# A change to a kernel

A Trainium2 kernel in Tile for eight cores. Each change is traced through the code before it is run; then its result is given, and at the end why.

## The reference

~~~python
import numpy as np
import jax
import jax.numpy as jnp
def _softmax(x, axis=-1):
    return jax.nn.softmax(x, axis=axis)
def _gelu(x):
    return jax.nn.gelu(x, approximate=True)
def _silu(x):
    return jax.nn.silu(x)
def _sigmoid(x):
    return jax.nn.sigmoid(x)
def _layernorm(x, axis=-1, eps=1e-05):
    m = jnp.mean(x, axis=axis, keepdims=True)
    v = jnp.var(x, axis=axis, keepdims=True)
    return (x - m) / jnp.sqrt(v + eps)
def _scatter_add(tgt, idx, src, axis=0):
    return tgt.at[idx].add(src)
def _segment_sum(src, seg, n):
    return jax.ops.segment_sum(src, seg, n)
kernel_name = 'mk_rec_standalone_d1_rec_r8_3d0e9f'
def setup_float32(seed: int=0):
    np.random.seed(seed)
    _w = jnp.asarray
    def _rec_inputs():
        import jax
        import jax.numpy as jnp
        _rk = jax.random.key(0)
        r_inputs = -0.000520686 + 1.00062 * jax.random.normal(jax.random.fold_in(_rk, 1), (512, 256), jnp.float32)
        return r_inputs
    r_inputs = _rec_inputs()
    def _L0_rec_setup():
        import jax, jax.numpy as jnp
        import numpy as np
        NUM_FIELDS = 32
        EMBED_DIM = 64
        CIN_UNITS = [128, 128, 128]
        BATCH = 1024
        key = jax.random.key(0)
        ks = jax.random.split(key, 9)
        inputs = jax.random.normal(ks[0], (BATCH, NUM_FIELDS * EMBED_DIM), dtype=jnp.float32)
        W1 = jax.random.normal(ks[1], (CIN_UNITS[0], NUM_FIELDS * NUM_FIELDS), dtype=jnp.float32) * 0.02
        b1 = jax.random.normal(ks[2], (CIN_UNITS[0],), dtype=jnp.float32) * 0.02
        W2 = jax.random.normal(ks[3], (CIN_UNITS[1], NUM_FIELDS * CIN_UNITS[0]), dtype=jnp.float32) * 0.02
        b2 = jax.random.normal(ks[4], (CIN_UNITS[1],), dtype=jnp.float32) * 0.02
        W3 = jax.random.normal(ks[5], (CIN_UNITS[2], NUM_FIELDS * CIN_UNITS[1]), dtype=jnp.float32) * 0.02
        b3 = jax.random.normal(ks[6], (CIN_UNITS[2],), dtype=jnp.float32) * 0.02
        fc_W = jax.random.normal(ks[7], (1, sum(CIN_UNITS)), dtype=jnp.float32) * 0.02
        fc_b = jax.random.normal(ks[8], (1,), dtype=jnp.float32) * 0.02
        return {'inputs': inputs, 'W1': W1, 'b1': b1, 'W2': W2, 'b2': b2, 'W3': W3, 'b3': b3, 'fc_W': fc_W, 'fc_b': fc_b}
    _L0_rec_all = _L0_rec_setup()
    _L0_rec_in = {k: v for k, v in _L0_rec_all.items() if k in ('W1', 'b1', 'W2', 'b2', 'W3', 'b3', 'fc_W', 'fc_b')}
    del _L0_rec_all
    return {'r_inputs': r_inputs, 'L0_rec_W1': _L0_rec_in['W1'], 'L0_rec_b1': _L0_rec_in['b1'], 'L0_rec_W2': _L0_rec_in['W2'], 'L0_rec_b2': _L0_rec_in['b2'], 'L0_rec_W3': _L0_rec_in['W3'], 'L0_rec_b3': _L0_rec_in['b3'], 'L0_rec_fc_W': _L0_rec_in['fc_W'], 'L0_rec_fc_b': _L0_rec_in['fc_b']}
def reference_float32(r_inputs, L0_rec_W1, L0_rec_b1, L0_rec_W2, L0_rec_b2, L0_rec_W3, L0_rec_b3, L0_rec_fc_W, L0_rec_fc_b):
    import jax
    import jax.numpy as jnp
    def _L0_rec_ref(inputs, W1, b1, W2, b2, W3, b3, fc_W, fc_b):
        import jax, jax.numpy as jnp
        import numpy as np
        NUM_FIELDS = 32
        EMBED_DIM = 64
        CIN_UNITS = [128, 128, 128]
        BATCH = 1024
        X0 = inputs.reshape(-1, NUM_FIELDS, EMBED_DIM)
        Xi = X0
        pools = []
        for W, b in ((W1, b1), (W2, b2), (W3, b3)):
            out_ch = W.shape[0]
            m = Xi.shape[1]
            Wr = W.reshape(out_ch, NUM_FIELDS, m)
            Xi = jnp.einsum('bhd,bmd,ohm->bod', X0, Xi, Wr) + b[None, :, None]
            pools.append(Xi.sum(axis=-1))
        concat = jnp.concatenate(pools, axis=-1)
        return concat @ fc_W.T + fc_b
    y = _L0_rec_ref(r_inputs, L0_rec_W1, L0_rec_b1, L0_rec_W2, L0_rec_b2, L0_rec_W3, L0_rec_b3, L0_rec_fc_W, L0_rec_fc_b)
    return y
_drawn_inputs = setup_float32
def setup_float32(seed=0):
    import zlib
    import numpy as np
    out = dict(_drawn_inputs(seed))
    spreads = {}
    factors = {}
    for name, (base, spread) in spreads.items():
        noise = np.random.default_rng([zlib.crc32(name.encode()), seed]).standard_normal(out[name].shape)
        drawn = base * np.exp(spread * noise) if base else spread * noise
        out[name] = jnp.asarray(drawn.astype(out[name].dtype))
    for name, factor in factors.items():
        out[name] = (out[name] * factor).astype(out[name].dtype)
    return out
def setup_inputs():
    return {k: jnp.asarray(v).astype(jnp.bfloat16) for k, v in setup_float32(0).items()}
def reference(**inputs):
    out = reference_float32(**{k: v.astype(jnp.float32) for k, v in inputs.items()})
    return jax.tree.map(lambda v: v.astype(jnp.bfloat16), out)
~~~

## The kernel

This version passes the check below.

~~~python
import struct
from concourse import bass, mybir
from concourse.ap import AP
BF = mybir.dt.bfloat16
F32 = mybir.dt.float32
ALU = mybir.AluOpType
ACTF = mybir.ActivationFunctionType
ENG = mybir.EngineType
GROUPS = [list(range(8))]
ONE_PAIR = struct.unpack("f", struct.pack("I", 0x3F803F80))[0]
def input_shard_spec():
    m = ("core_a", "core_b", "hbm")
    return {
        "r_inputs": (m, None),
        "L0_rec_W1": (m, None),
        "L0_rec_b1": (m,),
        "L0_rec_W2": (None, m),
        "L0_rec_W3": (None, m),
    }
def window(view, start, dims):
    return AP(view.tensor, view.offset + start, [list(view.ap[0])] + [list(d) for d in dims])
def kernel(tc, ins, outs):
    nc = tc.nc
    x, w1, w2, w3 = (ins[k] for k in ("r_inputs", "L0_rec_W1", "L0_rec_W2", "L0_rec_W3"))
    fcw, fcb = ins["L0_rec_fc_W"], ins["L0_rec_fc_b"]
    b1, b2, b3 = ins["L0_rec_b1"], ins["L0_rec_b2"], ins["L0_rec_b3"]
    with (
        tc.sbuf_pool(name="sb", bufs=1) as sb,
        tc.psum_pool(name="psA", bufs=5) as psA,
        tc.psum_pool(name="ps", bufs=1) as ps,
        nc.allow_non_contiguous_dma(reason="small vectors"),
        tc.manual_schedule(engines={ENG.PE, ENG.DVE, ENG.Activation, ENG.SP, ENG.Pool}),
    ):
        w3s = sb.tile([128, 4, 128], BF, name="w3s")
        w2s = sb.tile([128, 4, 128], BF, name="w2s")
        w1r = sb.tile([16, 1536], BF, name="w1r")
        w1u = sb.tile([16, 1056], BF, name="w1u")
        X0e = sb.tile([128, 512], BF, name="X0e")
        XD = sb.tile([128, 512], BF, name="XD")
        B = sb.tile([128, 512], BF, name="B")
        ones = sb.tile([128, 128], BF, name="ones")
        idh = sb.tile([128, 2, 32], BF, name="idh")
        idq = sb.tile([128, 64], BF, name="idq")
        E = sb.tile([128, 4, 4, 32], BF, name="E")
        ws = sb.tile([16, 17, 32], BF, name="ws")
        fcc = sb.tile([128, 3], BF, name="fcc")
        b2c = sb.tile([128, 1], BF, name="b2c")
        b3c = sb.tile([128, 1], BF, name="b3c")
        LB = sb.tile([128, 129], BF, name="LB")
        dm = sb.tile([128, 512], BF, name="dm")
        x1 = sb.tile([128, 4, 129], F32, name="x1")
        sel = sb.tile([128, 2], F32, name="sel")
        v3m = sb.tile([128, 4], BF, name="v3m")
        v3r = sb.tile([128, 35], BF, name="v3r")
        v3t = sb.tile([128, 2, 8, 4], BF, name="v3t")
        w1m = sb.tile([128, 5, 16], BF, name="w1m")
        w1t = sb.tile([128, 8, 5, 16], BF, name="w1t")
        cm = sb.tile([128, 128], BF, name="cm")
        clm = sb.tile([128, 128], BF, name="clm")
        Cf = sb.tile([128, 4, 128], BF, name="Cf")
        Cb = sb.tile([128, 4, 128], BF, name="Cb")
        cs = [sb.tile([128, 2, 128], BF, name=f"cs{k}") for k in range(2)]
        fcbb = sb.tile([2, 1], BF, name="fcbb")
        fcbf = sb.tile([2, 1], F32, name="fcbf")
        ym = sb.tile([2, 4], BF, name="ym")
        ya = sb.tile([2, 8, 4], BF, name="ya")
        ysum = sb.tile([128, 4], F32, name="ysum")
        junk = sb.tile([128, 4, 129], BF, name="junk")
        pid = nc.vector.partition_id()
        xv = x.rearrange("(b h4) (hh d) -> (h4 hh) b d", b=8, hh=4)
        nc.gpsimd.dma_start(out=fcc[:], in_=fcw.rearrange("a (j p) -> p (a j)", p=128))
        nc.sync.dma_start(out=X0e[0:32, :].rearrange("p (b d) -> p b d", b=8), in_=xv)
        nc.sync.dma_start(out=w1r[:, 0:1024], in_=w1[:, :])
        nc.sync.dma_start(out=w1u[:, 0:1024], in_=w1[:, :])
        nc.sync.dma_start(out=w1r[:, 1024:1536], in_=w1[:, 0:512])
        nc.sync.dma_start(out=w3s[:].rearrange("p a b -> p (a b)"), in_=w3[:, :])
        nc.sync.dma_start(out=w2s[:].rearrange("p a b -> p (a b)"), in_=w2[:, :])
        nc.vector.memset(ones[:].bitcast(F32), ONE_PAIR)
        nc.vector.memset(dm[:], 0.0)
        nc.gpsimd.affine_select(out=idh[:], in_=ones[:, 0:64].rearrange("p (u j) -> p u j", u=2),
                                pattern=[[0, 2], [-1, 32]], compare_op=ALU.is_equal,
                                fill=0.0, base=0, channel_multiplier=1)
        nc.gpsimd.memset(XD[:].bitcast(F32), ONE_PAIR)
        nc.vector.memset(LB[:], 0.0)
        nc.scalar.activation(junk[0:1, 0, 0:1], dm[0:1, 0:1], ACTF.Copy)
        nc.vector.memset(w1m[:], 0.0)
        idf = idh[:].rearrange("p u j -> p (u j)")
        nc.vector.tensor_copy(E[:].rearrange("p t q h -> p (t q) h"), window(idf, 1, [[1, 16], [1, 32]]))
        nc.scalar.activation(X0e[32:64, :].rearrange("p (a b) -> p a b", a=4),
                             ones[32:64].unsqueeze(1).to_broadcast([32, 4, 128]), ACTF.Copy)
        nc.vector.memset(X0e[64:128, :].bitcast(F32), ONE_PAIR)
        nc.sync.dma_start(out=w1m[32:33, 4, :], in_=b1.rearrange("(a p) -> a p", a=1))
        nc.sync.dma_start(out=LB[32:33, 0:128], in_=fcw[0:1, 0:128])
        nc.sync.dma_start(out=b2c[:], in_=b2.rearrange("(p a) -> p a", a=1))
        nc.sync.dma_start(out=b3c[:], in_=b3.rearrange("(p a) -> p a", a=1))
        nc.sync.dma_start(out=fcbb[:], in_=fcb.rearrange("(p a) -> p a", a=1).to_broadcast([2, 1]))
        nc.vector.memset(x1[:, :, 128:129], 1.0)
        nc.vector.memset(sel[:], 0.0)
        nc.vector.memset(sel[0:64, 0:1], 1.0)
        nc.vector.memset(sel[64:128, 1:2], 1.0)
        x1ps = ps.tile([128, 4, 128], F32, name="x1ps")
        x1all = x1ps[:].rearrange("p a b -> p (a b)")
        misc = ps.tile([128, 192], F32, name="misc")
        cps = ps.tile([128, 256], F32, name="cps")
        def keep_busy(n):
            for _ in range(n):
                nc.tensor.matmul(x1ps[:, 0], dm[:, 0:128], dm[:, 0:128], start=False, stop=False)
        with tc.collective(replica_groups=GROUPS, sems=6,
                           shared_outs=[v3t[:], w1t[:], Cf[:], Cb[:], LB[0:32, 0:128], ya[:]]) as cc:
            sv, sw, sc, sd, sl, sy = cc.sems
            XX = [sb.tile([128, 512], BF, name=f"xx{t}") for t in range(4)]
            def pick(k):
                A = psA.tile([128, 512], F32, name="A")
                nc.tensor.matmul(A[:], E[:, k].rearrange("p q h -> p (q h)"), X0e[:], start=True, stop=True)
                return A
            for _ in range(2):
                nc.tensor.matmul(x1ps[:, 0], dm[:, 0:128], dm[:, 0:128], start=True, stop=True)
            for k in range(3):
                nc.tensor.matmul(x1all, dm[:, 0:128], dm[:], start=True, stop=k < 2)
            A0 = pick(0)
            nc.vector.tensor_copy(B[0:32, :], X0e[0:32, :])
            nc.vector.tensor_copy(B[32:64, :], X0e[0:32, :])
            nc.scalar.activation(B[64:96, :], X0e[0:32, :], ACTF.Copy)
            nc.gpsimd.tensor_copy(B[96:128, :], X0e[0:32, :])
            nc.gpsimd.tensor_copy(XD[0:32, :], X0e[0:32, :])
            def rows(v, r):
                return v[:, 32 * r:32 * r + 512].rearrange("m (a b) -> m a b", b=32)[:, :, 0:16]
            nc.vector.tensor_copy(rows(w1u, 17), rows(w1r, 16))
            nc.vector.tensor_add(ws[:, 1:16], window(w1u[:], 1, [[1, 15], [33, 32]]),
                                 window(w1r[:], 32, [[32, 15], [33, 32]]))
            nc.gpsimd.tensor_copy(ws[:, 0:17:16], window(w1u[:], 0, [[16, 2], [33, 32]]))
            for i in range(4):
                nc.tensor.matmul(misc[:, i:i + 1], w3s[:, i, :], fcc[:, 2:3], start=True, stop=True)
            nc.scalar.activation(v3m[:], misc[:, 0:4], ACTF.Copy)
            iv = sum(cc.remote_dma_broadcast_einops(v3t[:, u], v3m[:], remote_sem=sv, repeat="R p f -> S p R f")
                     for u in range(2))
            cc.wait_inc(sv, iv, acquire=[v3t[:]])
            nc.gpsimd.tensor_mul(XD[96:128, :], X0e[0:32, :], X0e[0:32, :])
            for q in range(4):
                nc.gpsimd.tensor_copy(idq[32 * q:32 * q + 32, :], idf[0:32, :])
            V3 = v3t[:, 0].rearrange("p r f -> p (r f)")
            V3w = v3t[:].rearrange("p u r f -> p (u r f)")
            A1, A2 = pick(1), pick(2)
            Wp = psA.tile([128, 5, 16], F32, name="A")
            I16 = idh[0:16, 0, 0:16]
            wsf = ws[:].rearrange("m s h -> m (s h)")
            for t in range(4):
                nc.tensor.matmul(Wp[:, t], wsf[:, 128 * t + 32:128 * t + 160], I16, start=True, stop=True)
            nc.tensor.matmul(Wp[96:128, 4], wsf[:, 0:32], I16, start=True, stop=True, tile_position=(0, 96))
            nc.scalar.activation(w1m[:, 0:4], Wp[:, 0:4], ACTF.Copy)
            nc.scalar.activation(w1m[96:128, 4], Wp[96:128, 4], ACTF.Copy)
            iw = cc.remote_dma_broadcast_einops(w1t[:].rearrange("p r t m -> p r (t m)"),
                                                w1m[:].rearrange("p t m -> p (t m)"),
                                                remote_sem=sw, repeat="R p f -> S p R f")
            cc.wait_inc(sw, iw, acquire=[w1t[:]])
            nc.vector.tensor_mul(XX[0][:], A0[:], B[:])
            nc.vector.tensor_copy(v3r[:], V3w[:, bass.ds(pid * 4 + 1, 35)])
            nc.vector.tensor_mul(XX[1][:], A1[:], B[:])
            nc.vector.tensor_mul(XX[2][:], A2[:], B[:])
            for i in range(4):
                nc.tensor.matmul(cps[32 * i:32 * i + 32, 0:128], v3r[:, i:i + 32], w2s[:, i, :],
                                 start=True, stop=True, tile_position=(0, 32 * i))
            nc.scalar.activation(cm[:], cps[:, 0:128], ACTF.Copy)
            for sem, X, w in ((sd, Cb, 16), (sc, Cf, 0)):
                ic = sum(cc.remote_dma_broadcast_einops(X[i:128:4], cm[32 * i + w:32 * i + w + 16], remote_sem=sem,
                                                        repeat="R (T q) m -> S (q R) T m", sizes={"q": 4})
                         for i in range(4))
                cc.wait_inc(sem, ic, acquire=[X[:]])
            A3 = pick(3)
            a3 = sb.tile([128, 512], BF, name="a3")
            for i in range(4):
                nc.tensor.matmul(misc[32 * i:32 * i + 32, 64:192], fcc[:, 1:2].to_broadcast([128, 32]), w2s[:, i, :],
                                 start=True, stop=True, tile_position=(0, 32 * i))
            nc.tensor.matmul(misc[0:32, 8:9], V3, b2c[:], start=True, stop=True)
            nc.tensor.matmul(misc[32:33, 8:9], fcc[:, 1:2], b2c[:], start=True, stop=False)
            nc.tensor.matmul(misc[32:33, 8:9], fcc[:, 2:3], b3c[:], start=False, stop=True)
            nc.scalar.activation(clm[:], misc[:, 64:192], ACTF.Copy)
            il = cc.remote_dma_broadcast_einops(LB[0:32, 0:128], clm[0:128:32], remote_sem=sl,
                                                repeat="R h m -> S (R h) m")
            cc.wait_inc(sl, il, acquire=[LB[0:32, 0:128]])
            nc.scalar.activation(LB[0:33, 128:129], misc[0:33, 8:9], ACTF.Copy)
            nc.scalar.activation(a3[:], A3[:], ACTF.Copy)
            nc.vector.tensor_mul(XX[3][:], a3[:], B[:])
            keep_busy(6)
            blk = [slice(128 * k, 128 * k + 128) for k in range(4)]
            for t in (0, 1, 2, 4, 3):
                for k in range(4):
                    nc.tensor.matmul(x1ps[:, k].rearrange("p (r m) -> p r m", r=8), (XX[t] if t < 4 else XD)[:, blk[k]],
                                     w1t[:, :, t], start=False, stop=t == 3 and k == 3)
            nc.scalar.activation(x1[:, :, 0:128], x1ps[:], ACTF.Copy)
            csp = [cps, psA.tile([128, 256], F32, name="A")]
            for t in range(4):
                for q in (2, 1, 0, 3):
                    s = 4 * t + q + 1
                    tp, qp = divmod(15 - s, 4) if s < 16 else (3, 3)
                    lhs = idq[32 * qp:32 * qp + 32, s:s + 32] if s < 16 else dm[96:128, 0:32]
                    nc.tensor.matmul(csp[t // 2][32 * q:32 * q + 32, 128 * (t % 2):128 * (t % 2) + 128], lhs,
                                     Cb[32 * qp:32 * qp + 32, tp], start=True, stop=True,
                                     tile_position=(32 * qp, 32 * q))
            nc.gpsimd.tensor_copy(LB[96:128, 0:128], Cb[96:128, 3])
            for k in range(2):
                nc.vector.tensor_add(cs[k][:].rearrange("p t m -> p (t m)"), csp[k][:],
                                     Cf[:, 2 * k:2 * k + 2].rearrange("p t m -> p (t m)"))
            nc.vector.tensor_copy(fcbf[:], fcbb[:])
            dps = [psA.tile([128, 129], F32, name="A") for _ in range(4)]
            for k in range(4):
                nc.tensor.matmul(dps[k][:], XD[:, blk[k]], LB[:, 0:129], start=True, stop=False)
            for t in range(2):
                for k in range(4):
                    nc.tensor.matmul(dps[k][:, 0:128], XX[t][:, blk[k]], cs[0][:, t], start=False, stop=False)
            for k in range(4):
                for t in range(2):
                    nc.tensor.matmul(dps[k][:, 0:128], XX[2 + t][:, blk[k]], cs[1][:, t], start=False, stop=t == 1)
                nc.vector.scalar_tensor_tensor(junk[:, k], dps[k][:], 1.0, x1[:, k], ALU.mult, ALU.mult,
                                               accum_out=ysum[:, k:k + 1])
            nc.tensor.matmul(misc[0:2, 32:36], sel[:], ysum[:], start=True, stop=True)
            nc.vector.tensor_scalar(ym[:], misc[0:2, 32:36], fcbf[:], None, ALU.add)
            iy = cc.remote_dma_broadcast_einops(ya[:], ym[:], remote_sem=sy, repeat="R p f -> S p R f")
            cc.wait_inc(sy, iy, acquire=[ya[:]])
        nc.sync.dma_start(out=outs[0].rearrange("(r k i) a -> i (r k a)", r=8, k=4),
                          in_=ya[:].rearrange("p r k -> p (r k)"))
~~~

## The check

Each version is built for the chip and then run in the instruction-level simulator with its race detector on. The run must end, and the outputs must be finite and agree with the reference within bounds. A version can fail by a data race, a semaphore race, a deadlock, NaN or inf, wrong values, a read of memory that it has not written, or a refusal by the build. The simulator fills memory that was never written with NaN and refuses most reads of bytes that still belong to an earlier tile. Tile gives a tile its slot at its first write; tiles of one tag take their slots in the order in which the code first writes them, while other ready work may be reordered; a deadlock over slots is found when the kernel is built.

## Change 1, to the kernel above

~~~diff
--- before.py
+++ after.py
@@ -40,8 +40,9 @@
         B = sb.tile([128, 512], BF, name="B")
         ones = sb.tile([128, 128], BF, name="ones")
         idh = sb.tile([128, 2, 32], BF, name="idh")
-        idq = sb.tile([128, 64], BF, name="idq")
-        E = sb.tile([128, 4, 4, 32], BF, name="E")
+        idw = sb.tile([128, 2, 128], BF, name="idw")
+        P = sb.tile([128, 4, 32, 4], BF, name="P")
+        E = sb.tile([128, 5, 32, 4], BF, name="E")
         ws = sb.tile([16, 17, 32], BF, name="ws")
         fcc = sb.tile([128, 3], BF, name="fcc")
         b2c = sb.tile([128, 1], BF, name="b2c")
@@ -51,12 +52,13 @@
         x1 = sb.tile([128, 4, 129], F32, name="x1")
         sel = sb.tile([128, 2], F32, name="sel")
         v3m = sb.tile([128, 4], BF, name="v3m")
-        v3r = sb.tile([128, 35], BF, name="v3r")
+        v3r = sb.tile([128, 4, 4, 4, 2], BF, name="v3r")
+        v3d = sb.tile([128, 4], BF, name="v3d")
         v3t = sb.tile([128, 2, 8, 4], BF, name="v3t")
         w1m = sb.tile([128, 5, 16], BF, name="w1m")
         w1t = sb.tile([128, 8, 5, 16], BF, name="w1t")
         cm = sb.tile([128, 128], BF, name="cm")
-        clm = sb.tile([128, 128], BF, name="clm")
+        clm = sb.tile([128, 2, 128], BF, name="clm")
         Cf = sb.tile([128, 4, 128], BF, name="Cf")
         Cb = sb.tile([128, 4, 128], BF, name="Cb")
         cs = [sb.tile([128, 2, 128], BF, name=f"cs{k}") for k in range(2)]
@@ -69,11 +71,11 @@
         pid = nc.vector.partition_id()
         xv = x.rearrange("(b h4) (hh d) -> (h4 hh) b d", b=8, hh=4)
         nc.gpsimd.dma_start(out=fcc[:], in_=fcw.rearrange("a (j p) -> p (a j)", p=128))
+        nc.scalar.dma_start(out=w1r[:, 0:1024], in_=w1[:, :])
+        nc.scalar.dma_start(out=w1u[:, 0:1024], in_=w1[:, :])
         nc.sync.dma_start(out=X0e[0:32, :].rearrange("p (b d) -> p b d", b=8), in_=xv)
-        nc.sync.dma_start(out=w1r[:, 0:1024], in_=w1[:, :])
-        nc.sync.dma_start(out=w1u[:, 0:1024], in_=w1[:, :])
+        nc.sync.dma_start(out=w3s[:].rearrange("p a b -> p (a b)"), in_=w3[:, :])
         nc.sync.dma_start(out=w1r[:, 1024:1536], in_=w1[:, 0:512])
-        nc.sync.dma_start(out=w3s[:].rearrange("p a b -> p (a b)"), in_=w3[:, :])
         nc.sync.dma_start(out=w2s[:].rearrange("p a b -> p (a b)"), in_=w2[:, :])
         nc.vector.memset(ones[:].bitcast(F32), ONE_PAIR)
         nc.vector.memset(dm[:], 0.0)
@@ -85,12 +87,14 @@
         nc.scalar.activation(junk[0:1, 0, 0:1], dm[0:1, 0:1], ACTF.Copy)
         nc.vector.memset(w1m[:], 0.0)
         idf = idh[:].rearrange("p u j -> p (u j)")
-        nc.vector.tensor_copy(E[:].rearrange("p t q h -> p (t q) h"), window(idf, 1, [[1, 16], [1, 32]]))
+        nc.vector.tensor_copy(E[:, 4], window(idf, 0, [[1, 32], [0, 4]]))
+        nc.vector.tensor_copy(E[:, 0:4], window(idf, 1, [[4, 4], [1, 32], [1, 4]]))
+        nc.vector.tensor_scalar(E[:, 3, :, 3:4], E[:, 3, :, 3:4], 0.5, None, ALU.mult)
         nc.scalar.activation(X0e[32:64, :].rearrange("p (a b) -> p a b", a=4),
                              ones[32:64].unsqueeze(1).to_broadcast([32, 4, 128]), ACTF.Copy)
         nc.vector.memset(X0e[64:128, :].bitcast(F32), ONE_PAIR)
-        nc.sync.dma_start(out=w1m[32:33, 4, :], in_=b1.rearrange("(a p) -> a p", a=1))
-        nc.sync.dma_start(out=LB[32:33, 0:128], in_=fcw[0:1, 0:128])
+        nc.sync.dma_start(out=w1m[64:65, 4, :], in_=b1.rearrange("(a p) -> a p", a=1))
+        nc.sync.dma_start(out=LB[64:65, 0:128], in_=fcw[0:1, 0:128])
         nc.sync.dma_start(out=b2c[:], in_=b2.rearrange("(p a) -> p a", a=1))
         nc.sync.dma_start(out=b3c[:], in_=b3.rearrange("(p a) -> p a", a=1))
         nc.sync.dma_start(out=fcbb[:], in_=fcb.rearrange("(p a) -> p a", a=1).to_broadcast([2, 1]))
@@ -100,85 +104,93 @@
         nc.vector.memset(sel[64:128, 1:2], 1.0)
         x1ps = ps.tile([128, 4, 128], F32, name="x1ps")
         x1all = x1ps[:].rearrange("p a b -> p (a b)")
-        misc = ps.tile([128, 192], F32, name="misc")
+        misc = ps.tile([128, 320], F32, name="misc")
         cps = ps.tile([128, 256], F32, name="cps")
         def keep_busy(n):
             for _ in range(n):
                 nc.tensor.matmul(x1ps[:, 0], dm[:, 0:128], dm[:, 0:128], start=False, stop=False)
         with tc.collective(replica_groups=GROUPS, sems=6,
-                           shared_outs=[v3t[:], w1t[:], Cf[:], Cb[:], LB[0:32, 0:128], ya[:]]) as cc:
+                           shared_outs=[v3t[:], w1t[:], Cf[:], Cb[:], LB[0:64, 0:128], ya[:]]) as cc:
             sv, sw, sc, sd, sl, sy = cc.sems
+            nc.gpsimd.affine_select(out=idw[:], in_=ones[:].unsqueeze(1).to_broadcast([128, 2, 128]),
+                                    pattern=[[0, 2], [-1, 128]], compare_op=ALU.is_equal,
+                                    fill=0.0, base=0, channel_multiplier=1)
             XX = [sb.tile([128, 512], BF, name=f"xx{t}") for t in range(4)]
-            def pick(k):
-                A = psA.tile([128, 512], F32, name="A")
-                nc.tensor.matmul(A[:], E[:, k].rearrange("p q h -> p (q h)"), X0e[:], start=True, stop=True)
+            def pick(k, cols=slice(0, 512)):
+                A = psA.tile([128, cols.stop - cols.start], F32, name="A")
+                nc.tensor.matmul(A[:], E[:, k].rearrange("p h q -> p (h q)"), X0e[:, cols], start=True, stop=True)
                 return A
             for _ in range(2):
                 nc.tensor.matmul(x1ps[:, 0], dm[:, 0:128], dm[:, 0:128], start=True, stop=True)
-            for k in range(3):
-                nc.tensor.matmul(x1all, dm[:, 0:128], dm[:], start=True, stop=k < 2)
-            A0 = pick(0)
-            nc.vector.tensor_copy(B[0:32, :], X0e[0:32, :])
-            nc.vector.tensor_copy(B[32:64, :], X0e[0:32, :])
-            nc.scalar.activation(B[64:96, :], X0e[0:32, :], ACTF.Copy)
-            nc.gpsimd.tensor_copy(B[96:128, :], X0e[0:32, :])
-            nc.gpsimd.tensor_copy(XD[0:32, :], X0e[0:32, :])
+            nc.tensor.matmul(x1all, dm[:, 0:128], dm[:], start=True, stop=False)
+            halves = [slice(256 * k, 256 * k + 256) for k in range(2)]
+            Bp = [pick(4, c) for c in halves]
+            nc.scalar.activation(B[:, halves[0]], Bp[0][:], ACTF.Copy)
+            keep_busy(2)
             def rows(v, r):
                 return v[:, 32 * r:32 * r + 512].rearrange("m (a b) -> m a b", b=32)[:, :, 0:16]
             nc.vector.tensor_copy(rows(w1u, 17), rows(w1r, 16))
-            nc.vector.tensor_add(ws[:, 1:16], window(w1u[:], 1, [[1, 15], [33, 32]]),
-                                 window(w1r[:], 32, [[32, 15], [33, 32]]))
-            nc.gpsimd.tensor_copy(ws[:, 0:17:16], window(w1u[:], 0, [[16, 2], [33, 32]]))
+            nc.vector.tensor_add(ws[:, 1:17], window(w1u[:], 1, [[1, 16], [33, 32]]),
+                                 window(w1r[:], 32, [[32, 16], [33, 32]]))
+            nc.gpsimd.tensor_copy(ws[:, 0], window(w1u[:], 0, [[33, 32]]))
             for i in range(4):
                 nc.tensor.matmul(misc[:, i:i + 1], w3s[:, i, :], fcc[:, 2:3], start=True, stop=True)
             nc.scalar.activation(v3m[:], misc[:, 0:4], ACTF.Copy)
             iv = sum(cc.remote_dma_broadcast_einops(v3t[:, u], v3m[:], remote_sem=sv, repeat="R p f -> S p R f")
                      for u in range(2))
             cc.wait_inc(sv, iv, acquire=[v3t[:]])
-            nc.gpsimd.tensor_mul(XD[96:128, :], X0e[0:32, :], X0e[0:32, :])
-            for q in range(4):
-                nc.gpsimd.tensor_copy(idq[32 * q:32 * q + 32, :], idf[0:32, :])
+            nc.scalar.activation(B[:, halves[1]], Bp[1][:], ACTF.Copy)
+            nc.gpsimd.tensor_copy(XD[0:32, :], X0e[0:32, :])
+            nc.gpsimd.tensor_mul(XD[32:64, :], X0e[0:32, :], X0e[0:32, :])
+            nc.gpsimd.tensor_copy(P[:], window(idw[:].rearrange("p u j -> p (u j)"), 7, [[16, 4], [4, 32], [3, 4]]))
             V3 = v3t[:, 0].rearrange("p r f -> p (r f)")
             V3w = v3t[:].rearrange("p u r f -> p (u r f)")
-            A1, A2 = pick(1), pick(2)
+            A0, A1 = pick(0), pick(1)
             Wp = psA.tile([128, 5, 16], F32, name="A")
             I16 = idh[0:16, 0, 0:16]
             wsf = ws[:].rearrange("m s h -> m (s h)")
             for t in range(4):
                 nc.tensor.matmul(Wp[:, t], wsf[:, 128 * t + 32:128 * t + 160], I16, start=True, stop=True)
-            nc.tensor.matmul(Wp[96:128, 4], wsf[:, 0:32], I16, start=True, stop=True, tile_position=(0, 96))
+            nc.tensor.matmul(Wp[32:64, 4], wsf[:, 0:32], I16, start=True, stop=True, tile_position=(0, 32))
             nc.scalar.activation(w1m[:, 0:4], Wp[:, 0:4], ACTF.Copy)
-            nc.scalar.activation(w1m[96:128, 4], Wp[96:128, 4], ACTF.Copy)
+            nc.scalar.activation(w1m[32:64, 4], Wp[32:64, 4], ACTF.Copy)
             iw = cc.remote_dma_broadcast_einops(w1t[:].rearrange("p r t m -> p r (t m)"),
                                                 w1m[:].rearrange("p t m -> p (t m)"),
                                                 remote_sem=sw, repeat="R p f -> S p R f")
             cc.wait_inc(sw, iw, acquire=[w1t[:]])
+            for w, s in ((1, 16), (0, 1)):
+                v = V3w[:, bass.ds(pid * 4 + s, 19)]
+                nc.vector.tensor_copy(v3r[:, :, :, :, w], window(v, 0, [[1, 4], [1, 4], [4, 4]]))
             nc.vector.tensor_mul(XX[0][:], A0[:], B[:])
-            nc.vector.tensor_copy(v3r[:], V3w[:, bass.ds(pid * 4 + 1, 35)])
+            nc.vector.tensor_copy(v3d[:], V3w[:, bass.ds(pid * 4, 4)])
             nc.vector.tensor_mul(XX[1][:], A1[:], B[:])
-            nc.vector.tensor_mul(XX[2][:], A2[:], B[:])
-            for i in range(4):
-                nc.tensor.matmul(cps[32 * i:32 * i + 32, 0:128], v3r[:, i:i + 32], w2s[:, i, :],
+            for i in range(4):
+                nc.tensor.matmul(cps[32 * i:32 * i + 32, 0:128], v3r[:, i].rearrange("p q t w -> p (q t w)"), w2s[:, i, :],
                                  start=True, stop=True, tile_position=(0, 32 * i))
             nc.scalar.activation(cm[:], cps[:, 0:128], ACTF.Copy)
-            for sem, X, w in ((sd, Cb, 16), (sc, Cf, 0)):
-                ic = sum(cc.remote_dma_broadcast_einops(X[i:128:4], cm[32 * i + w:32 * i + w + 16], remote_sem=sem,
-                                                        repeat="R (T q) m -> S (q R) T m", sizes={"q": 4})
-                         for i in range(4))
+            for sem, X, w in ((sd, Cb, 1), (sc, Cf, 0)):
+                ic = cc.remote_dma_broadcast_einops(
+                    X[:], cm[w:128:2], remote_sem=sem, repeat="R (p t) m -> S (R p) t m", sizes={"t": 4})
                 cc.wait_inc(sem, ic, acquire=[X[:]])
+            A2 = pick(2)
             A3 = pick(3)
+            nc.vector.tensor_mul(XX[2][:], A2[:], B[:])
             a3 = sb.tile([128, 512], BF, name="a3")
             for i in range(4):
                 nc.tensor.matmul(misc[32 * i:32 * i + 32, 64:192], fcc[:, 1:2].to_broadcast([128, 32]), w2s[:, i, :],
                                  start=True, stop=True, tile_position=(0, 32 * i))
+            for i in range(4):
+                nc.tensor.matmul(misc[32 * i:32 * i + 32, 192:320], v3d[:, i:i + 1].to_broadcast([128, 32]),
+                                 w2s[:, i, :], start=True, stop=True, tile_position=(0, 32 * i))
+            nc.tensor.matmul(misc[0:65, 8:9], dm[:, 0:65], dm[:, 0:1], start=True, stop=True)
             nc.tensor.matmul(misc[0:32, 8:9], V3, b2c[:], start=True, stop=True)
-            nc.tensor.matmul(misc[32:33, 8:9], fcc[:, 1:2], b2c[:], start=True, stop=False)
-            nc.tensor.matmul(misc[32:33, 8:9], fcc[:, 2:3], b3c[:], start=False, stop=True)
-            nc.scalar.activation(clm[:], misc[:, 64:192], ACTF.Copy)
-            il = cc.remote_dma_broadcast_einops(LB[0:32, 0:128], clm[0:128:32], remote_sem=sl,
-                                                repeat="R h m -> S (R h) m")
-            cc.wait_inc(sl, il, acquire=[LB[0:32, 0:128]])
-            nc.scalar.activation(LB[0:33, 128:129], misc[0:33, 8:9], ACTF.Copy)
+            nc.tensor.matmul(misc[64:65, 8:9], fcc[:, 1:2], b2c[:], start=True, stop=False)
+            nc.tensor.matmul(misc[64:65, 8:9], fcc[:, 2:3], b3c[:], start=False, stop=True)
+            nc.scalar.activation(clm[:].rearrange("p x m -> p (x m)"), misc[:, 64:320], ACTF.Copy)
+            il = cc.remote_dma_broadcast_einops(LB[0:64, 0:128], clm[0:128:32], remote_sem=sl,
+                                                repeat="R h x m -> S (x R h) m")
+            cc.wait_inc(sl, il, acquire=[LB[0:64, 0:128]])
+            nc.scalar.activation(LB[0:65, 128:129], misc[0:65, 8:9], ACTF.Copy)
             nc.scalar.activation(a3[:], A3[:], ACTF.Copy)
             nc.vector.tensor_mul(XX[3][:], a3[:], B[:])
             keep_busy(6)
@@ -190,14 +202,8 @@
             nc.scalar.activation(x1[:, :, 0:128], x1ps[:], ACTF.Copy)
             csp = [cps, psA.tile([128, 256], F32, name="A")]
             for t in range(4):
-                for q in (2, 1, 0, 3):
-                    s = 4 * t + q + 1
-                    tp, qp = divmod(15 - s, 4) if s < 16 else (3, 3)
-                    lhs = idq[32 * qp:32 * qp + 32, s:s + 32] if s < 16 else dm[96:128, 0:32]
-                    nc.tensor.matmul(csp[t // 2][32 * q:32 * q + 32, 128 * (t % 2):128 * (t % 2) + 128], lhs,
-                                     Cb[32 * qp:32 * qp + 32, tp], start=True, stop=True,
-                                     tile_position=(32 * qp, 32 * q))
-            nc.gpsimd.tensor_copy(LB[96:128, 0:128], Cb[96:128, 3])
+                nc.tensor.matmul(csp[t // 2][:, 128 * (t % 2):128 * (t % 2) + 128],
+                                 P[:, t].rearrange("p h q -> p (h q)"), Cb[:, 3 - t], start=True, stop=True)
             for k in range(2):
                 nc.vector.tensor_add(cs[k][:].rearrange("p t m -> p (t m)"), csp[k][:],
                                      Cf[:, 2 * k:2 * k + 2].rearrange("p t m -> p (t m)"))
~~~

### Trace

1. Hunks in order.
   - New tiles idw [128,2,128], P [128,4,32,4], v3d; idq goes. E becomes [128,5,32,4], v3r [128,4,4,4,2], clm [128,2,128].
   - The two w1 loads move to the scalar queue; w3s moves before the w1r tail.
   - E is built as one block for B plus four blocks, with a 0.5 scale on one column set. The b1 and fcw rows move from partition 32 to 64.
   - misc grows to 320 columns; shared_outs takes LB[0:64]. idw is made by affine_select; pick gains a column range.
   - B comes from two PSUM picks. ws[:, 1:17] is one add; ws[:, 0] is a copy.
   - XD squares move to 32:64; P is a window of idw; the diagonal Wp slice moves to 32:64.
   - v3r is built by two windowed copies; Cf and Cb each take one broadcast. New matmuls fill misc 192:320 and zero misc[0:65, 8:9].
   - The 16 small reversal matmuls become four with P; the gpsimd copy into LB[96:128] goes.

2. What pair does row j of XX[t] hold now? `window(idf, 1, [[4, 4], [1, 32], [1, 4]])` gives E[:, t, h, q] = idf column 1+4t+h+q. The largest is 1+12+31+3 = 47, inside 64. pick flattens `"p h q -> p (h q)"`, so column j = 4h+q. E[:, 4] uses step 0 over q, so B row 4h+q is X[h]. With s = 4t+q+1, XX[t] row 4h+q is X[h]·X[(h+s) mod 32]. Row 0 is (h=0, s=1), row 1 is (h=0, s=2), row 5 is (h=1, s=2) at t=0. The layout has changed from 32q+h to 4h+q.

3. Is s=16 weighted rightly? E[:, 3, :, 3:4] is scaled by 0.5, and s=16 visits each pair twice. ws[:, 16] is now W[h,h+16]+W[h+16,h], so the half is right. Indices: w1u reaches 16+33·31 = 1039 < 1056; w1r reaches 32·16+33·31 = 1535 < 1536. The copied rows 17..32, columns 0..15, cover the wraps. Values and bounds agree.

4. Does layer 1's weight follow the new row order? The ws tile is still `[16, 17, 32]`, and the unchanged line is `wsf = ws[:].rearrange("m s h -> m (s h)")`. The lhsT slice is `wsf[:, 128 * t + 32:128 * t + 160]`. Its column j is s = 4t+1+j//32, h = j mod 32. TensorE computes lhsT.T @ rhs, so Wp[j, t] is the weight for (j//32, j mod 32), that is 32q+h.
   - t=0, j=0: weight s=1, h=0; product s=1, h=0. These agree.
   - t=0, j=1: weight s=1, h=1; product s=2, h=0. These differ.
   - t=1, j=66: weight s=7, h=2; product q=2, h=16, so s=7, h=16. These differ.
   - t=3, j=127: weight s=16, h=31; product s=16, h=31. These agree.

5. Is there a later permutation that puts it right? `w1m[:, 0:4], Wp[:, 0:4]` keeps partitions. The broadcast `"R p f -> S p R f"` keeps p. Then `(XX[t] if t < 4 else XD)[:, blk[k]]` and `w1t[:, :, t]` are contracted row with row. Nothing reorders. Nearly every off-diagonal term of layer 1 therefore takes another pair's weight, and the halved s=16 products fall on the wrong weights too. This is finite and wrong.

6. Do the other layouts use 4h+q? v3r[:, i, q, t, w] reads V3w at 4·pid+s+i+q+4t with s = 1 or 16; the window's last offset is 18 of 19, and 28+16+18 = 62 < 64. cps row is 32i+8q+2t+w. `cm[w:128:2]` gives rows 16i+4q+t, and `"(R p) t m"` places them at partition 16R+4i+q = 4h+q with h = 4R+i. Cf is in the new order, unlike w1t. How window carries a register-held offset through `view.offset` is not shown.

7. Does P reverse correctly? Term s at h needs Cb at h' = h+s with distance 32-s, so t' = 3-t and q' = 3-q. Its row is 4(h+1+4t+q)+3-q = 7+16t+4h+3q. That is P's window exactly; its maximum is 7+48+124+9 = 188 < 256. `Cb[:, 3 - t]` matches. Layers 2 and 3 agree with the new XX.

8. Diagonal and bias rows: XD[32:64] holds squares, w1m[32:64, 4] holds ws[:, 0], and LB[32:64] holds the v3d products through `(x R h)`. Row 64 is 1 in XD, with b1 and fcw beside it. Rows 65:128 of `w1m[:, 4]` and of LB are zero by memset. LB[0:65, 128:129] reads misc[0:65, 8:9], whose rows 32:64 are zeroed by the dm matmul, so no unwritten PSUM is read there.

9. PSUM flags and banks. misc is 320·4 = 1280 bytes, one bank. Each start=True clears bits but not data, as the Trainium skill's PSUM page says, and row 64's accumulating pair is consecutive. Banks: 5+1+1+1 = 8.

10. Could tag A deadlock? First writes: Bp0, Bp1, A0, A1, Wp, then A2 on Bp0's slot, A3 on Bp1's, csp and the four dps on those of A0, A1, Wp, A2, A3. Both Bp readers are ACT copies that come before A2 in program order and need nothing later. XX[0..3] are written before the dps matmuls. No cycle appears.

11. Operands: GpSimd touches only SBUF in the XD, P, idw and ws lines. The PSUM reads of Bp and misc are on ScalarE. The M=32 matmul at `tile_position=(0, 32)` matches its start partition 32. The waits on sd and sc now carry ic of one broadcast each, taken from the call's return, so counts follow.

12. Weighing: no earlier stop shows itself in the printed lines. The w1 row order against XX's row order is certain on every schedule and corrupts x1, which multiplies every dps in ysum. The dynamic window offset stays the one unseen risk and comes second. The forecast is a run that ends with finite outputs that differ from the reference.

Verdict before the run: it gives wrong values (chance of passing: 4 in 100).

### Result

The version gave wrong values.

~~~text
AssertionError: relative error 1.146230e+00 > 2e-2
assert 1.146230000708667 < 0.02
~~~

## Trying a fix

Steps 4 and 5 found it: `ws[:, 1:17]` stores weights as 32q+h, while `XX[t]` rows are 4h+q. Contracting them against each other corrupts `x1`, hence the relative error 1.146230e+00 against 2e-2. The add must store each block in 4h+q order, keeping `wsf` slices contiguous.

~~~diff
--- before.py
+++ after.py
@@ -131,6 +131,7 @@
                 return v[:, 32 * r:32 * r + 512].rearrange("m (a b) -> m a b", b=32)[:, :, 0:16]
             nc.vector.tensor_copy(rows(w1u, 17), rows(w1r, 16))
-            nc.vector.tensor_add(ws[:, 1:17], window(w1u[:], 1, [[1, 16], [33, 32]]),
-                                 window(w1r[:], 32, [[32, 16], [33, 32]]))
+            nc.vector.tensor_add(ws[:].rearrange("m s h -> m (s h)")[:, 32:544].rearrange("m (t h q) -> m t h q", t=4, q=4),
+                                 window(w1u[:], 1, [[4, 4], [33, 32], [1, 4]]),
+                                 window(w1r[:], 32, [[128, 4], [33, 32], [32, 4]]))
             nc.gpsimd.tensor_copy(ws[:, 0], window(w1u[:], 0, [[33, 32]]))
             for i in range(4):
~~~

Column 32+128t+4h+q now holds the weight of s=4t+q+1 at h, the row order of `XX[t]`. The read maxima stay 1039 and 1535, and the diagonal block 0:32 is untouched. The new risks are an add over three free dimensions and the register-held offset under `window`, whose error the first fault could have hidden. Rounding and ordering are otherwise unchanged, so a pass is likely. Chance of passing: 85 in 100.

The patched version passed the check.

The pass confirms that storing `ws` in 4h+q order cures the fault, with nothing of change 1 given up and no ordering added. Neither risk named in the forecast, the add over three free dimensions and the register-held offset under `window`, came true in the simulator run. The code shows no second place that needs mending.

## Why change 1 failed

The deciding rule is lhsT.T @ rhs, from the Trainium skill's TensorE page: both operands pair by partition, so a permutation of one operand's rows must be made in the other too. Before the change `E` was flattened by `"p q h -> p (q h)"`, which gave the pair products the same 32q+h order as `ws`. A chip would compute the same wrong sum.

The trace in hindsight. Step 4 decided it, by setting 32q+h against 4h+q, and step 5 closed off a later reordering.

Step 5 has one false remark: "the halved s=16 products fall on the wrong weights too". At t=3, q=3 the row with h=31 is row 127 in both orders, as step 4 found, so 31 of those 32 products are misplaced. Step 11 is too wide in "The PSUM reads of Bp and misc are on ScalarE": the unchanged `nc.vector.tensor_scalar(ym[:], misc[0:2, 32:36], fcbf[:], None, ALU.add)` reads misc on VectorE. VectorE may read PSUM, so nothing turns on it.

The other numbers recount correctly: 1039, 1535, 62, 188, 1280 bytes and the eight banks.

Step 6 left open how `window` carries a register-held offset, which is also step 12's second-ranked risk. The failing run could not settle it, because the order of `ws` alone made its values wrong. The patched version keeps `window(v, 0, [[1, 4], [1, 4], [4, 4]])` and agrees with the reference within the bound, so in the simulator the doubt is closed.

To carry over. When a change permutes the rows of one matmul operand, work out the row index of every operand contracted with it, including those whose lines the diff leaves untouched.
